# A change to a kernel

A Trainium2 kernel in raw Bass. Each change is traced through the code before it is run; then its result is given, and at the end why.

## The inputs

From the reference program:

~~~python
kernel_name = 'mk_adaln_d1_jaxref_r4_543b01'
~~~

The reference program's inputs, by name, type and shape:

~~~text
L0_attn_x: float32 [8, 512, 256]
L0_attn_norm_w: float32 [256]
L0_attn_W_in: float32 [256, 1024]
L0_attn_conv_w: float32 [512, 1, 4]
L0_attn_conv_b: float32 [512]
L0_attn_W_x: float32 [512, 96]
L0_attn_W_dt: float32 [64, 512]
L0_attn_b_dt: float32 [512]
L0_attn_A_log: float32 [512, 16]
L0_attn_D_skip: float32 [512]
L0_attn_W_out: float32 [512, 256]
L0_ffn_Wg: float32 [256, 8]
L0_ffn_gamma: float32 [8, 256]
L0_ffn_beta: float32 [8, 256]
L0_ffn_W1: float32 [8, 256, 1024]
L0_ffn_b1: float32 [8, 1024]
L0_ffn_W2: float32 [8, 1024, 256]
L0_ffn_b2: float32 [8, 256]
L0_c: float32 [8, 256]
L0_wmod: float32 [256, 1536]
~~~

## The kernel

This version passes the check below. Parts that the changes do not touch are left out, as marked.

~~~python
import concourse.bass as bass
from concourse import mybir
from contextlib import ExitStack
F32 = mybir.dt.float32
U32 = mybir.dt.uint32
I32 = mybir.dt.int32
ALU = mybir.AluOpType
ACT = mybir.ActivationFunctionType
AX = mybir.AxisListType
NB, L, D = 8, 512, 256
DIN, NS, R, K = 512, 16, 64, 4
E, F = 8, 1024
P = 128
NTOK = NB * L
CH = DIN // P
TI = L // P
DC = D // P
FC = F // P
XD = R + 2 * NS
# ... lines 20 to 23 left out
BEGIN = 12
TILES = 2 * NTOK // P + E - 1
TABLES = ((0, 9), (9, 32), (41, TILES - 41))
XR, YR = 5, 4
UNITS = NS * CH
PAD = K - 1
# ... lines 30 to 35 left out
def adaln_kernel(nc, x, norm_w, W_in, conv_w, conv_b, W_x, W_dt, b_dt, A_log, D_skip, W_out,
                 Wg, gamma, beta, W1, b1, W2, b2, cT, wmod, out):
# ... lines 38 to 40 left out
    b_d = dram("b_d", (NB, NS, L))
# ... lines 42 to 44 left out
    with ctx:
        def sb(name, shape, dt=F32, stack=ctx):
            return stack.enter_context(nc.sbuf_tensor(name, shape, dt))
        def sem(name):
            return ctx.enter_context(nc.semaphore(name))
        ident = sb("ident", [P, P])
        tab = sb("tile_table", [1, 2, TILES], I32)
        psum = ctx.enter_context(nc.psum_tensor("psum", [P, 8, 512], F32))
# ... lines 53 to 59 stand in the diff
                gamma, beta, W1, b1, W2, b2)
def program(nc, ctx, sem, ident, tab, PS, T, dA, Q, MOD_PS, YT, mod_d, b_d, h_d, rows_d, out,
            x, norm_w, W_in, conv_w, conv_b, W_x, W_dt, b_dt, A_log, D_skip, W_out, Wg, cT, wmod,
            gamma, beta, W1, b1, W2, b2):
    with ExitStack() as own:
        def sb(name, shape, dt=F32):
            return own.enter_context(nc.sbuf_tensor(name, shape, dt))
# ... lines 67 to 69 left out
        wdt = wdt_b2[0:R, :]
        b2row = wdt_b2[R:R + 1, :].rearrange("p (r d) -> p r d", r=2)
        wout = sb("wout", [P, CH, D])
        wg = sb("wg", [P, DC, E])
        nw = sb("nw", [P, DC])
        cw = sb("cw", [P, CH, K])
        cb = sb("cb", [P, CH])
        bdt = sb("bdt", [P, CH])
# ... lines 78 to 82 left out
        hmod = sb("hmod", [P, TI, D])
        hres = sb("hres", [P, TI, D])
        modp_flat = sb("modp", [P, 2 * D + 4])
        modp = modp_flat[:, 0:2 * D].rearrange("p (m d) -> p m d", m=2)
        modo = sb("modo", [P, 4, D])
        xn = sb("xn", [P, TI, D])
        xnT = sb("xnT", [P, DC, L])
# ... lines 90 to 96 left out
        xd = xn[0:XD, 2:4, :].rearrange("p i d -> p (i d)")
# ... lines 98 to 106 left out
        xin, xres = xf, x1
# ... lines 108 to 111 left out
        xgT = sb("xgT", [P, DC, P])
# ... lines 113 to 120 left out
        b2_sb = brep[:, :, :].rearrange("p s l -> p (s l)").rearrange("p (e d) -> p e d", d=D)
# ... lines 122 to 126 left out
        cols = sb("cols", [P, 2, FC + 2 * DC])
# ... lines 128 to 130 left out
        prod = sb("prod", [P, 2 * TI, E])
# ... lines 132 to 136 left out
        zeros = sb("zeros", [P, P])
        ones = sb("ones", [P, P])
# ... lines 139 to 157 left out
        rs1 = sb("rs1", [P, NB * TI])
        nb1 = sb("nb1", [P, NB * TI])
        tmp1 = sb("tmp1", [P, NB * TI])
        ssq = sb("ssq", [P, TI])
        sc = sb("sc", [P, TI, E])
        top = sb("top", [P, TI, 8])
        tix = sb("tix", [P, TI, 8], U32)
        tif = sb("tif", [P, TI, 2])
# ... lines 166 to 172 stand in the diff
        def two_of(t):
# ... lines 174 to 180 stand in the diff
        s_relu0 = sem("first_softplus_relu")
        s_sp0 = sem("first_softplus_parts")
        s_dt0 = sem("first_dt_halves")
        s_u0 = sem("first_u_halves")
        s_modps = sem("mod_ps")
        s_m8 = sem("mod_rows_copied")
# ... lines 187 to 190 left out
        s_xin = sem("x_loaded")
        s_modp = sem("modp_loaded")
# ... lines 193 to 198 left out
        s_ln1r = sem("ln1_rstd")
        s_hn = sem("x_normalised")
        s_h = sem("h_ready")
        s_sq = sem("square_sums")
        s_rms = sem("rms_rstd")
        s_xn = sem("xn_ready")
        s_xntp = sem("xnT_ps")
        s_xnt0 = sem("xnT_first_chunk_ready")
        s_xnt = sem("xnT_ready")
# ... lines 208 to 219 left out
        s_dtp = sem("dt_ps")
# ... lines 221 to 225 left out
        s_dA = sem("dA_ready")
# ... lines 227 to 253 left out
        s_act = sem("act_links")
# ... lines 255 to 273 left out
        s_cl = [sem(f"tile_columns_loaded{i}") for i in range(2)]
# ... lines 275 to 277 left out
        s_txt = sem("tile_x_ready")
        s_idx = sem("tile_ids_ready")
        s_thp = sem("tile_h_ps")
# ... lines 281 to 287 left out
        s_b2 = sem("b2_of_all_loaded")
# ... lines 289 to 292 left out
        X0_PS = PS[:, 0:4, :]
# ... lines 294 to 339 left out
        def hl(t):
            first = 0 if t % 2 else 2
            return PS[:, first:first + 2, :].rearrange("p b (f t) -> p (b f) t", t=P)
        def xl(t):
            if t == BEGIN:
                at = Q[:, XB, 0:D]
            elif t == BEGIN + 1:
                at = PS[:, 0, 0:D]
            else:
                at = PS[:, 6 + t % 2, D:2 * D]
# ... lines 350 to 353 left out
            if t == TABLES[2][0]:
                eng.wait_ge(s_tab, 3)
            return eng.value_load(tab[0:1, 0, t:t + 1], min_val=0, max_val=E - 1)
# ... lines 357 to 365 stand in the diff
                             (wg[:, :, :], Wg.rearrange("(k p) n -> p k n", p=P))):
                sp.dma_start(dst, src).then_inc(s_w, 16)
            sp.wait_ge(s_modr, 1)
            sp.dma_start(mod_d[:, 0:2 * D], m8[:, 0:2 * D]).then_inc(s_modst, 16)
            sp.wait_ge(s_modst, 16)
            def mod_rows(n, first, count, dst):
                rows = mod_d[bass.ds(n, 1), first * D:(first + count) * D]
                return dict(out=dst.rearrange("p m d -> p (m d)"), in_=rows.to_broadcast([P, count * D]))
            def rows(t, n):
                return t[bass.ds(n * L, L), :].rearrange("(i p) d -> p i d", p=P)
            def load(n):
                after(sp, s_base, n - 3)
                after(sp, s_xh, n - 3)
                sp.wait_ge(s_h, n)
                sp.dma_start(xin[:, :, :], rows(x, n)).then_inc(s_xin, 16)
                sp.dma_start(**mod_rows(n, 0, 2, modp[:, :, :])).then_inc(s_modp, 16)
            def store_h(n):
                sp.wait_ge(s_h, n + 1)
                sp.dma_start(rows(h_d, n), hmod[:, :, :]).then_inc(s_hst, 16)
# ... lines 385 to 388 left out
            def load_mod(n):
                after(sp, s_base, n)
                sp.dma_start(**mod_rows(n, 2, 4, modo[:, :, :])).then_inc(s_oload, 16)
# ... lines 392 to 394 left out
            def load_gate(n):
                after(sp, s_sc, 16 * 2 * TI * n)
                for i in range(TI):
                    sp.dma_start(xrow[:, i, D + 2:XW], mod_d[n:n + 1, 5 * D:6 * D].to_broadcast([P, D])).then_inc(s_gl, 16)
            def load_brep(n, s):
# ... lines 400 to 402 left out
                sp.dma_start(brep[:, s % 4, :], b_d[bass.ds(n, 1), s, :].to_broadcast([P, L])).then_inc(s_br[s % 4], 16)
# ... lines 404 to 408 left out
            def tile_rows(t):
# ... lines 410 to 413 left out
                elif t >= LATE:
                    sp.wait_ge(s_h, NB)
                row = sp.value_load(tab[0:1, 1, t:t + 1], min_val=0, max_val=E * EROWS)
                sp.dma_start(xg(t), rows_d[bass.ds(row, P), :]).then_inc(s_xl[buffer_of(t)], 16)
# ... lines 418 to 420 left out
                sp.dma_start(cols[:, r, 0:FC], b1[:, bass.ds(e * FC, FC)]).then_inc(s_cl[r], 16)
                sp.dma_start(cols[:, r, FC:FC + DC], gamma[:, bass.ds(e * DC, DC)]).then_inc(s_cl[r], 16)
                sp.dma_start(cols[:, r, FC + DC:], beta[:, bass.ds(e * DC, DC)]).then_inc(s_cl[r], 16)
                after(sp, s_ty1, t - 1)
                sp.dma_start(b2row[:, r, :], b2[:, bass.ds(e * D, D)]).then_inc(s_bl[r], 16)
            def tile_pieces(t, which):
                e = expert_of(t)
                for k in which:
# ... lines 429 to 433 left out
                    half = slice((k % 2) * 512, (k % 2 + 1) * 512)
# ... lines 435 to 441 left out
            def late_rows(t):
# ... lines 443 to 454 left out
                sp.dma_start(xgl(t), rows_d[bass.ds(row, P), :]).then_inc(s_cx[i % XR], 16)
            def late_w1(t):
                if t < BEGIN + 2:
                    for g in range(4 * BEGIN - 5, 4 * BEGIN):
                        if slot_of(g) in ((1, 2) if t == BEGIN else (3, 4)):
                            sp.wait_ge(*piece_read(g))
                else:
                    sp.wait_ge(s_thp, 2 * (t - 2) + 2)
                e = expert_of(t)
                sp.dma_start(w1_of[t % 2], W1[bass.ds(e, 1), :, :].rearrange("a (k p) f -> p (a k) f", p=P)).then_inc(s_w1[t % 2], 16)
            def all_w2(e):
                sp.dma_start(w2_sb[:, e, :, :], W2[e].rearrange("(k p) d -> p k d", p=P)).then_inc(s_we, 16)
# ... lines 467 to 482 stand in the diff
                store_h(1)
            def body(n, p, has_o, has_p, has_r):
                t = 2 * (n - 3)
                for s in range(NS):
# ... lines 487 to 497 left out
                    if n == 7 and s == 5:
# ... lines 499 to 504 left out
                        sp.dma_start(b1_sb[:, :], b1).then_inc(s_small, 16)
# ... lines 506 to 539 left out
            def epilogue():
# ... lines 541 to 543 left out
                load_mod(NB - 1)
                load_x(NB - 1)
                first_columns(BEGIN)
                late_w1(BEGIN)
# ... lines 548 to 567 stand in the diff
                sp.wait_ge(s_st, 16 * TILES)
                sp.wait_ge(s_bast, 16 * NB)
            sequences(prologue, body, epilogue)
        @block.gpsimd
        def _(pool):
            pool.memset(mhalf[:, :], -0.5)
            pool.memset(mone[:, :], -1.0)
            pool.memset(ones[:, :], 1.0)
            pool.memset(used[:, :], 0.0)
            pool.memset(zeros[:, :], 0.0)
            for k in range(2):
                pool.memset(last_of[:, k:k + 1], float(TABLES[k][1] - 1))
# ... lines 580 to 598 left out
            def rstd_on(s, count, which, src, add, ready):
                nc.gpsimd.tensor_tensor(tmp[:, which, :], src, add, ALU.add).then_inc(s, 1)
                pool.wait_ge(s, count)
                return nc.gpsimd.tensor_tensor(rs[:, which, :], tmp[:, which, :], mhalf[:, 0:TI], ALU.pow).then_inc(ready, 1)
            def shift_on(s, count, which, ready):
                nc.gpsimd.tensor_tensor(nb[:, which, :], mv[:, which, :, 0], mone[:, 0:TI], ALU.mult).then_inc(s, 1)
                pool.wait_ge(s, count)
                nc.gpsimd.tensor_tensor(nb[:, which, :], nb[:, which, :], rs[:, which, :], ALU.mult).then_inc(ready, 1)
            def ln1(first, count, group):
                at = slice(first * TI, (first + count) * TI)
                many = slice(0, count * TI)
                pool.wait_ge(s_ln1, first + count)
                nc.gpsimd.tensor_tensor(tmp1[:, at], mv1[:, at, 1], eps[:, 0, many], ALU.add).then_inc(pl1, 1)
                nc.gpsimd.tensor_tensor(nb1[:, at], mv1[:, at, 0], mone[:, many], ALU.mult).then_inc(pl1, 1)
                pool.wait_ge(pl1, 3 * group + 2)
                nc.gpsimd.tensor_tensor(rs1[:, at], tmp1[:, at], mhalf[:, many], ALU.pow).then_inc(pl1, 1)
                pool.wait_ge(pl1, 3 * group + 3)
# ... lines 616 to 623 stand in the diff
            def rms(n):
                pool.wait_ge(s_sq, n + 1)
                rstd_on(pr, n + 1, 3, ssq[:, :], eps[:, 0, 0:TI], s_rms)
            def gate(n, p, chunks=range(CH)):
                pool.wait_ge(s_zs, n + 1)
                for c in chunks:
                    pool.wait_ge(s_g, n * CH + c + 1)
                    nc.gpsimd.tensor_tensor(gT[:, c, :], gT[:, c, :], sz[p][:, c, :], ALU.mult).then_inc(s_gate, 1)
# ... lines 632 to 635 left out
            def o_scale(n):
                pool.wait_ge(s_x1n, n + 1)
                nc.gpsimd.tensor_tensor(xf[:, :, :], xf[:, :, :], modo[:, 2, :].unsqueeze(1).to_broadcast([P, TI, D]), ALU.mult).then_inc(ol, 1)
            def o_shift(n):
                pool.wait_ge(ol, 8 * n + 4)
                nc.gpsimd.tensor_tensor(xf[:, :, :], xf[:, :, :], modo[:, 1, :].unsqueeze(1).to_broadcast([P, TI, D]), ALU.add).then_inc(s_xfm, 1)
# ... lines 642 to 647 left out
            def base_gate(n):
# ... lines 649 to 651 left out
                nc.gpsimd.tensor_tensor(gated_rows(n), xf[:, :, :], modo[:, 3, :].unsqueeze(1).to_broadcast([P, TI, D]), ALU.mult).then_inc(ol, 1)
            def base_sum(n):
                pool.wait_ge(ol, 8 * n + 8)
                nc.gpsimd.tensor_tensor(x1[:, :, :], x1[:, :, :], gated_rows(n), ALU.add).then_inc(s_base, 1)
            def token_mask(n):
                pool.wait_ge(s_oh, n + 1)
                after(pool, s_cntp, n)
                nc.gpsimd.tensor_tensor(mask[:, :, :], ohs[:, 0, :, :], ohs[:, 1, :, :], ALU.add).then_inc(s_mask, 1)
            def positions(n):
# ... lines 661 to 663 left out
                nc.gpsimd.tensor_tensor(by_k, cnt_sb[:, 0:TI, :].unsqueeze(1).to_broadcast([P, 2, TI, E]), ohs[:, :, :, :],
                                        ALU.mult).then_inc(s_pos, 1)
                nc.gpsimd.tensor_copy(xrow[:, :, D + 1], ids[:, n * TI:(n + 1) * TI]).then_inc(s_ids, 1)
                pool.wait_ge(s_pos, 5 * n + 1)
                nc.gpsimd.tensor_tensor(prod[:, :, 0:4], prod[:, :, 0:4], prod[:, :, 4:8], ALU.add).then_inc(s_pos, 1)
                pool.wait_ge(s_pos, 5 * n + 2)
                nc.gpsimd.tensor_tensor(prod[:, :, 0:2], prod[:, :, 0:2], prod[:, :, 2:4], ALU.add).then_inc(s_pos, 1)
                pool.wait_ge(s_pos, 5 * n + 3)
                nc.gpsimd.tensor_tensor(prod[:, :, 0], prod[:, :, 0], prod[:, :, 1], ALU.add).then_inc(s_pos, 1)
                pool.wait_ge(s_pos, 5 * n + 4)
                nc.gpsimd.tensor_copy(slots[:, :], prod[:, :, 0]).then_inc(s_pos, 1)
# ... lines 675 to 712 left out
            def choose(k):
                first, count = TABLES[k]
# ... lines 715 to 720 left out
                if k < 2:
                    nc.gpsimd.tensor_tensor(taken[:, :], rk[:, :], last_of[:, k:k + 1].to_broadcast([P, E]), ALU.subtract).then_inc(s_took, 1)
                nc.gpsimd.tensor_tensor(sel(k), rk[:, :].unsqueeze(2).to_broadcast([P, E, count]),
                                        jrow[:, 0:count].unsqueeze(1).to_broadcast([P, E, count]), ALU.subtract).then_inc(s_sel, 1)
            def chosen(k):
                first, count = TABLES[k]
                pool.wait_ge(s_sel, 4 * k + 3)
                nc.gpsimd.tensor_tensor(sel(k), sel(k), av[:, :].unsqueeze(2).to_broadcast([P, E, count]), ALU.mult).then_inc(s_sel, 1)
                if k < 2:
                    pool.wait_ge(s_took, 5 * k + 3)
                    nc.gpsimd.tensor_tensor(taken[:, :], taken[:, :], av[:, :], ALU.mult).then_inc(s_took, 1)
                    pool.wait_ge(s_took, 5 * k + 4)
                    nc.gpsimd.tensor_tensor(used[:, :], used[:, :], taken[:, :], ALU.add).then_inc(s_took, 1)
            def tile_out(t):
# ... lines 735 to 738 left out
                pool.indirect_dma_start(out, bass.IndirectOffsetOnAxis(ap=idx[:, t % 2:t % 2 + 1], axis=0),
                                        ysb[:, :], None, bounds_check=NTOK - 1, oob_is_err=False, compute_op=ALU.add).then_inc(s_st, 16)
            def late_out(t):
# ... lines 742 to 745 left out
                pool.indirect_dma_start(out, bass.IndirectOffsetOnAxis(ap=token[:, i % XR:i % XR + 1], axis=0),
                                        ysl[:, i % YR, :], None, bounds_check=NTOK - 1, oob_is_err=False, compute_op=ALU.add).then_inc(s_st, 16)
            def inputs(n, p, s, has_before, chunks=range(CH)):
                if chunks[0] == 0:
                    pool.wait_ge(s_br[s % 4], 16 * (n * (NS // 4) + s // 4 + 1))
                for c in chunks:
                    i = n * UNITS + s * CH + c
                    if s == 0 and has_before and c == 0:
                        pool.wait_ge(s_u, n)
                    if s == 0 and not has_before and c % 2 == 0:
                        pool.wait_ge(s_u0, c // 2 + 1)
# ... lines 757 to 762 stand in the diff
                p_mod(1)
                ln1(2, 2, 2)
            def body(n, p, has_o, has_p, has_r):
# ... lines 766 to 855 left out
                        send_rows(NB - 1, 1)
                    if t in (29, 30, 31):
                        pads_out(range(3 * (t - 29), 3 * (t - 28)))
# ... lines 859 to 871 stand in the diff
                    act.dma_start(xrow[:, i, D + 2:XW], mod_d[n:n + 1, 5 * D:6 * D].to_broadcast([P, D])).then_inc(s_gl, 16)
            def store_base(n):
                act.wait_ge(s_base, n + 1)
                act.dma_start(out[n * L:(n + 1) * L, :].rearrange("(i p) d -> p i d", p=P), x1[:, :, :]).then_inc(s_bast, 16)
            def mod_copy(j):
                act.wait_ge(s_modps, j + 1)
                nc.scalar.activation(m8[:, j * 512:(j + 1) * 512], MOD_PS[0:NB, j, :], ACT.Copy).then_inc(s_m8, 1)
            def decay_rates():
                nc.scalar.activation(aneg[:, :, :], aneg[:, :, :], ACT.Exp).then_inc(s_aexp, 1)
                act.wait_ge(s_aexp, 1)
                nc.scalar.activation(aneg[:, :, :], aneg[:, :, :], ACT.Copy, scale=-1.0).then_inc(s_aexp, 1)
                act.wait_ge(s_aexp, 2)
            def normalise(dst, src, which, tiles=range(TI)):
                for i in tiles:
                    last = nc.scalar.activation(dst[:, i, :], src[:, i, :], ACT.Identity, bias=nb[:, which, i:i + 1],
                                                scale=rs[:, which, i:i + 1])
                return last
            def p_norm(n, src, group, at):
                act.wait_ge(s_ln1r, group + 1)
                after(act, s_hst, 16 * n)
                after(act, s_xn, n)
                for i in range(TI):
                    last = nc.scalar.activation(hmod[:, i, :], src[:, i, :], ACT.Identity, bias=nb1[:, at(i)], scale=rs1[:, at(i)])
                last.then_inc(s_hn, 1)
            def p_norm_loaded(n, group):
                act.wait_ge(s_xin, 16 * n)
                p_norm(n, xin, group, lambda i: slice(n * TI + i, n * TI + i + 1))
            def squares(n, tiles):
                if tiles[0] == 0:
                    act.wait_ge(s_h, n + 1)
                    after(act, s_xntp, n)
                    after(act, s_bst, 16 * n if n >= 2 else 0)
                for i in tiles:
                    last = nc.scalar.activation(xn[:, i, :], hmod[:, i, :], ACT.Square, scale=float(D) ** -0.5, accum_out=ssq[:, i:i + 1])
                if tiles[-1] == TI - 1:
                    last.then_inc(s_sq, 1)
# ... lines 908 to 914 left out
            def norm_t(n, c):
                act.wait_ge(s_xntp, n + 1)
                nc.scalar.activation(xnT[:, c, :], Q[:, c, :], ACT.Copy, scale=nw[:, c:c + 1]).then_inc(s_xnt if c else s_xnt0, 1)
            def conv_in(n, p, c, bank):
                act.wait_ge(s_xip, n * CH + c + 1)
                nc.scalar.activation(xc[p][:, c, :], Q[:, bank, :], ACT.Identity, bias=cb[:, c:c + 1],
                                     scale=cw[:, c, PAD:K]).then_inc(s_xi, 1)
# ... lines 922 to 934 left out
            def xd_copy(n):
                act.wait_ge(s_xdp, n + 1)
                after(act, s_bst, 16 * n)
                nc.scalar.activation(xd[:, :], Q[0:XD, XB, :], ACT.Copy).then_inc(s_xd, 1)
                act.wait_ge(s_xd, n + 1)
                act.dma_start(b_d[n:n + 1, :, :].rearrange("a s l -> (a s) l"), xd[R:R + NS, :]).then_inc(s_bst, 16)
            def c_copy(n, p):
                act.wait_ge(s_cp, n + 1)
                nc.scalar.activation(ct[:, p, :, :], Q[:, XB, 0:TI * XD].rearrange("p (i n) -> p i n", i=TI)[:, :, R + NS:XD],
                                     ACT.Copy).then_inc(s_c, 1)
# ... lines 945 to 968 left out
            def decays(n, p, s, chunks, has_before):
                for c in chunks:
# ... lines 971 to 976 left out
                    nc.scalar.activation(dA[:, i % DA_RING, :], dt[p][:, c, :], ACT.Exp,
                                         scale=aneg[:, c, s:s + 1]).then_inc(s_dA, 1)
# ... lines 979 to 997 left out
            def count_in(n):
# ... lines 999 to 1001 left out
                nc.scalar.activation(cnt_sb[:, :, :], Q[:, XB, 0:(TI + 1) * E].rearrange("p (i e) -> p i e", e=E), ACT.Copy).then_inc(s_cnt, 1)
            def full_tiles(k):
# ... lines 1004 to 1006 left out
                nc.scalar.activation(full[:, :], full[:, :], ACT.Relu, bias=1.0, scale=-1.0).then_inc(s_full, 1)
            def rank_in(k, bank):
                act.wait_ge(s_rkp, k + 1)
                nc.scalar.activation(rk[:, :], Q[:, bank, 0:E], ACT.Copy).then_inc(s_rk, 1)
            def one_hots(k):
                act.wait_ge(s_sel, 4 * k + 1)
                nc.scalar.activation(sel(k), sel(k), ACT.Abs).then_inc(s_sel, 1)
# ... lines 1014 to 1017 left out
                nc.scalar.activation(sel(k), sel(k), ACT.Relu, bias=1.0, scale=-1.0).then_inc(s_sel, 1)
                if k < 2:
                    act.wait_ge(s_took, 5 * k + 2)
                    nc.scalar.activation(taken[:, :], taken[:, :], ACT.Relu, bias=1.0, scale=-1.0).then_inc(s_took, 1)
            def table_in(k, bank):
                first, count = TABLES[k]
                act.wait_ge(s_tabp, k + 1)
                nc.scalar.activation(tab[0:1, :, first:first + count],
                                     Q[0:1, bank, 0:128].rearrange("p (a j) -> p a j", a=2)[:, :, 0:count], ACT.Copy).then_inc(s_tab, 1)
            def tile_xin(t):
                r = t % 2
                act.wait_ge(s_txp, t + 1)
                act.wait_ge(s_cl[r], 48 * (t // 2 + 1))
                after(act, s_st, 16 * (t - 1))
                bank = banks(t)[0]
                for k in range(DC):
                    last = nc.scalar.activation(xgT[:, k, :], bank[:, k * P:(k + 1) * P], ACT.Identity,
                                                bias=cols[:, r, FC + DC + k:FC + DC + k + 1], scale=cols[:, r, FC + k:FC + k + 1])
                last.then_inc(s_txt, 1)
                tile_id(t)
            def tile_id(t):
                r = t % 2
                act.wait_ge(s_txp, t + 1)
                after(act, s_st, 16 * (t - 1))
                nc.scalar.activation(idx[:, r:r + 1], xg(t)[:, D + 1:D + 2], ACT.Copy).then_inc(s_idx, 1)
# ... lines 1043 to 1051 stand in the diff
                last.then_inc(s_txt, 1)
            def first_hin(t):
                r = t % 2
                act.wait_ge(s_thp, 2 * t + 2)
                act.wait_ge(s_typ, t - 1)
                for f in range(FC):
                    last = nc.scalar.activation(hT_late[r][:, f, :], hl(t)[:, f, :], ACT.Relu, bias=cols[:, r, f:f + 1])
                last.then_inc(s_th, 2)
            def tile_hin(t, half):
                r = t % 2
                act.wait_ge(s_thp, 2 * t + half + 1)
# ... lines 1063 to 1065 left out
                    act.wait_ge(s_hst, 16 * NB)
                bank = banks(t)[1 + half]
                for f in range(FC // 2):
                    g = half * (FC // 2) + f
# ... lines 1070 to 1082 stand in the diff
                def conv_first(c):
                    act.wait_ge(s_xip, c + 1)
                    nc.scalar.activation(xc[0][:, c, :], X0_PS[:, c, :], ACT.Identity, bias=cb[:, c:c + 1],
                                         scale=cw[:, c, PAD:K]).then_inc(s_xi, 1)
                def silu_first(c):
                    act.wait_ge(s_tap, PAD * (c + 1))
                    nc.scalar.activation(xc[0][:, c, :], xc[0][:, c, :], ACT.Silu).then_inc(s_xc0, 1)
                def z_first(c):
                    act.wait_ge(s_zp, c + 1)
                    nc.scalar.activation(sz[0][:, c, :], Z0_PS[c], ACT.Copy).then_inc(s_z, 1)
# ... lines 1093 to 1095 left out
                conv_first(2)
                silu_first(1)
                conv_first(3)
                silu_first(2)
# ... lines 1100 to 1109 stand in the diff
                        nc.scalar.activation(u[0][:, c, :], X0_PS[:, c, :], ACT.Abs, bias=bdt[:, c:c + 1]).then_inc(s_act, 1)
                        act.wait_ge(s_act, 2 * c + 1)
                        nc.scalar.activation(u[0][:, c, :], u[0][:, c, :], ACT.Exp, scale=-1.0).then_inc(s_act, 1)
# ... lines 1113 to 1118 stand in the diff
                t = 2 * (n - 3)
                for s in range(NS):
                    decays(n, p, s, (0,), has_o)
# ... lines 1122 to 1219 left out
                    if has_r and s == 14:
                        squares(n + 2, range(TI))
                    if n == 6 and s == 15:
                        tile_hin(t + 1, 0)
                        tile_hin(t + 1, 1)
            def epilogue():
# ... lines 1226 to 1232 stand in the diff
                scores_in(NB - 1)
                o_xhat(NB - 1, range(TI))
                store_base(NB - 1)
# ... lines 1236 to 1238 left out
                rank_in(2, OB)
                one_hots(2)
                table_in(2, XB)
# ... lines 1242 to 1256 stand in the diff
                    for i in range(TI):
                        last = nc.tensor.transpose(Q[:, c, i * P:(i + 1) * P], xn[:, i, c * P:(c + 1) * P], ident[:, :])
                last.then_inc(s_xntp, 1)
            def in_proj_x(n, c, bank, taps):
# ... lines 1261 to 1263 left out
                for k in range(DC):
                    if c == 0 and k == 1:
                        pe.wait_ge(s_xnt, n + 1)
                    last = nc.tensor.matmul(Q[:, bank, :], win[:, k, c * P:(c + 1) * P], xnT[:, k, :],
# ... lines 1268 to 1290 left out
            def dt_proj(n, c):
# ... lines 1292 to 1295 left out
                nc.tensor.matmul(Q[:, BANK[c], :], wdt[:, c * P:(c + 1) * P], xd[0:R, :],
                                 start=True, stop=True).then_inc(s_dtp, 1)
# ... lines 1298 to 1326 left out
            def out_proj(n, projected, i):
# ... lines 1328 to 1333 left out
                nc.tensor.matmul(Q[:, OB, at], ident[:, :], hres[:, i, :], start=True, stop=False)
                for c in range(CH):
                    if i == 0:
                        pe.wait_ge(s_gate, n * CH + c + 1)
                    last = nc.tensor.matmul(Q[:, OB, at], gT[:, c, i * P:(i + 1) * P], wout[:, c, :], start=False, stop=(c == CH - 1))
                last.then_inc(s_op, 1)
            def xf_t(n):
                pe.wait_ge(s_xfm, n + 1)
                for c in range(DC):
                    for i in range(TI):
                        last = nc.tensor.transpose(Q[:, c, i * P:(i + 1) * P], xf[:, i, c * P:(c + 1) * P], ident[:, :])
                last.then_inc(s_xftp, 1)
            def scores(n):
                pe.wait_ge(s_xft, n + 1)
                for i in range(TI):
                    for c in range(DC):
# ... lines 1350 to 1360 stand in the diff
                def z_first(c):
                    for k in range(DC):
                        last = nc.tensor.matmul(Z0_PS[c], win[:, k, DIN + c * P:DIN + (c + 1) * P], xnT[:, k, :],
# ... lines 1364 to 1367 left out
                for c in range(CH):
                    pe.wait_ge(s_xc0, c + 1)
                    last = nc.tensor.matmul(Q[0:XD, XB, :], wx[:, c, :], xc[0][:, c, :],
                                            start=(c == 0), stop=(c == CH - 1))
# ... lines 1372 to 1382 stand in the diff
                pe.wait_ge(s_mask, n + 1)
                at = Q[:, XB, 0:(TI + 1) * E].rearrange("p (i e) -> p i e", e=E)
                nc.tensor.matmul(at, ones[0:1, :], cnt_sb[0:1, TI, :].unsqueeze(1).to_broadcast([1, TI + 1, E]),
                                 start=True, stop=False, skip_group_check=True)
                nc.tensor.matmul(at[:, 0:TI, :], lower[:, :], mask[:, :, :], start=False, stop=False, skip_group_check=True)
                for i in range(TI):
                    last = nc.tensor.matmul(at[:, i + 1:, :], ones[:, :], mask[:, i:i + 1, :].to_broadcast([P, TI - i, E]),
                                            start=False, stop=(i == TI - 1), skip_group_check=True)
                last.then_inc(s_cntp, 1)
            def rank(k, bank):
                pe.wait_ge(s_av, k + 1)
                at = Q[:, bank, 0:E]
                nc.tensor.matmul(at, lower[:, :], av[:, :], start=True, stop=False, skip_group_check=True)
                for e in range(E - 1):
                    last = nc.tensor.matmul(at[:, e + 1:], ones[:, :], av[:, e:e + 1].to_broadcast([P, E - 1 - e]),
                                            start=False, stop=(e == E - 2), skip_group_check=True)
                last.then_inc(s_rkp, 1)
            def table(k, bank):
                first, count = TABLES[k]
# ... lines 1402 to 1417 left out
            def tile_h(t, half):
                pe.wait_ge(s_txt, t + 1)
# ... lines 1420 to 1429 left out
                last.then_inc(s_thp, 1)
            def tile_y(t, half):
                bank = banks(t)[3][:, 0:D]
                pe.wait_ge(s_th, 2 * t + (half + 1 if t in LOOSE else 2))
# ... lines 1434 to 1677 left out
        def _(dve):
            own_o = sem("dve_links_o")
            count = [0]
# ... lines 1681 to 1690 left out
            def then(ins):
                steps[0] += 1
                ins.then_inc(setup, 1)
                dve.wait_ge(setup, steps[0])
# ... lines 1695 to 1748 left out
            def add_y(n, p, s, i):
                dve.wait_ge(s_tr, n * UNITS + TI * s + 2 * i + 1)
                c_s = ct[:, p, i, s:s + 1]
                if s == 0:
                    after(dve, s_base, n - 1)
                    ins = nc.vector.tensor_scalar(y[p][:, i, :], T[:, 0, :], c_s, None, ALU.mult)
                else:
                    dve.wait_ge(s_y, DT * (n * NS + s - 1) + i + 1)
                    ins = nc.vector.scalar_tensor_tensor(y[p][:, i, :], T[:, 0, :], c_s, y[p][:, i, :], ALU.mult, ALU.add)
# ... lines 1758 to 1766 left out
            def o_resid_half(n, half):
# ... lines 1768 to 1773 left out
                nc.vector.tensor_tensor(x1[:, at, :], projected, x1[:, at, :], ALU.add).then_inc(s_opr, 1)
# ... lines 1775 to 1780 left out
            def o_scores(n):
                dve.wait_ge(s_scp, n + 1)
                nc.vector.tensor_copy(sc[:, :, :], Q[:, XB, 0:TI * E].rearrange("p (i e) -> p i e", i=TI)).then_inc(s_scr, 1)
# ... lines 1784 to 1800 left out
            def o_base(n):
# ... lines 1802 to 1806 left out
                nc.vector.tensor_tensor(w2s[:, :], vd[:, 1, :], vd[:, 3, :], ALU.mult).then_inc(s_wts, 1)
            def tile_xin(t):
                r = t % 2
                dve.wait_ge(s_txp, t + 1)
                dve.wait_ge(s_cl[r], 48 * (t // 2 + 1))
                after(dve, s_thp, 2 * t)
                for k in range(DC):
                    last = nc.vector.tensor_scalar(xgT[:, k, :], banks(t)[0][:, k * P:(k + 1) * P], cols[:, r, FC + k:FC + k + 1],
                                                   cols[:, r, FC + DC + k:FC + DC + k + 1], ALU.mult, ALU.add)
                last.then_inc(s_txt, 1)
            def tile_yin(t):
                dve.wait_ge(s_typ, t + 1)
                after(dve, s_st, 16 * t)
                nc.vector.scalar_tensor_tensor(ysb[:, :], banks(t)[3][:, 0:D], xg(t)[:, D:D + 1], xg(t)[:, D + 2:XW],
                                               ALU.mult, ALU.mult).then_inc(s_yin, 1)
# ... lines 1822 to 1827 stand in the diff
                x_stats(1)
# ... lines 1829 to 1845 stand in the diff
                        late = PAD - k
                        if k > 0:
                            dve.wait_ge(s_tap, c * PAD + k)
                        nc.vector.scalar_tensor_tensor(xc[0][:, c, late:], X0_PS[:, c, 0:L - late], cw[:, c, k:k + 1],
# ... lines 1850 to 1860 stand in the diff
                    dve.wait_ge(s_dt0, half + 1)
                    nc.vector.tensor_tensor(u[0][:, at, :], dt[0][:, at, :], xc[0][:, at, :], ALU.mult).then_inc(s_u0, 1)
            def body(n, p, has_o, has_p, has_r):
# ... lines 1864 to 1915 left out
            def late_xin(t):
                i = t - BEGIN
                e = expert_on(dve, t)
                dve.wait_ge(s_txp, t + 1)
                after(dve, s_thp, 2 * (t - 2) + 2)
                for k in range(DC):
                    at = bass.ds(e * DC + k, 1)
                    last = nc.vector.tensor_scalar(xgT_of[t % 2][:, k, :], xl(t)[:, k, :], gam[:, at], bet[:, at], ALU.mult, ALU.add)
                last.then_inc(s_txt, 1)
            def late_hin(t):
                e = expert_on(dve, t)
                dve.wait_ge(s_thp, 2 * t + 2)
                dve.wait_ge(s_typ, t - 1)
                for f in range(FC):
                    last = nc.vector.tensor_scalar(hT_late[t % 2][:, f, :], hl(t)[:, f, :], b1_sb[:, bass.ds(e * FC + f, 1)], 0.0,
                                                   ALU.add, ALU.max)
                last.then_inc(s_th, 2)
            def late_yin(t):
# ... lines 1934 to 1939 left out
                nc.vector.tensor_tensor(ysl[:, i % YR, :], PS[:, 6 + t % 2, 0:D],
                                        b2_sb[:, bass.ds(e, 1), :].rearrange("p a d -> p (a d)"), ALU.add).then_inc(s_yb, 1)
                dve.wait_ge(s_yb, i + 1)
                nc.vector.scalar_tensor_tensor(ysl[:, i % YR, :], ysl[:, i % YR, :], xgl(t)[:, D:D + 1], xgl(t)[:, D + 2:XW],
                                               ALU.mult, ALU.mult).then_inc(s_yin, 1)
# ... lines 1945 to 1960 stand in the diff
                    if t == 17:
                        o_resid_half(NB - 1, 1)
                        o_resid(NB - 1)
# ... lines 1964 to 1970 left out
                late_yin(TILES - 1)
# ... lines 1972 to 2009 left out
~~~

## The check

Each version is built for the chip and then run in the instruction-level simulator with its race detector on. The run must end, and the outputs must be finite and agree with the reference within bounds. A version can fail by a data race, a semaphore race, a deadlock, NaN or inf, wrong values, a read of memory that it has not written, or a refusal by the build. The simulator fills memory that was never written with NaN and refuses most reads of bytes that still belong to an earlier tile.

## Change 1, to the kernel above

~~~diff
--- before.py
+++ after.py
@@ -53,7 +53,7 @@
         T = psum[:, 0:2, :]
         dA = psum[:, 2:4, :]
         Q = psum[:, 4:6, :]
-        MOD_PS = psum[:, 5:8, :]
+        MOD_PS = psum[:, 1:4, :]
         YT = psum[:, 4:8, :]
         program(nc, ctx, sem, ident, tab, psum, T, dA, Q, MOD_PS, YT, mod_d, b_d, h_d, rows_d, out,
                 x, norm_w, W_in, conv_w, conv_b, W_x, W_dt, b_dt, A_log, D_skip, W_out, Wg, cT, wmod,
@@ -166,7 +166,8 @@
         vd = sb("vd", [P, 4, TI])
         spare = sb("spare", [P, 1])
         eps = sb("eps", [P, 2, 4 * TI])
-        cts = xn[:, 0, 0:DC * NB].rearrange("p (k b) -> p k b", k=DC)
+        c0 = xgT[:, :, :]
+        cts = prod[:, 0:DC, :]
         wmod_sb = w2_sb[:, 6:8, :, :].rearrange("p a k d -> p (a k d)")[:, 0:DC * 6 * D].rearrange("p (k n) -> p k n", k=DC)
         m8 = w2_sb[0:NB, 3, :, :].rearrange("p k d -> p (k d)")[:, 0:6 * D]
         m8n = gT[0:NB, 0, 0:2 * D].rearrange("p (a d) -> p a d", a=2)
@@ -174,7 +175,13 @@
             return [t[1][:, 2 * k:2 * k + 2, :].rearrange("p c l -> p (c l)").rearrange("p (i d) -> p i d", d=D) for k in range(2)]
         xs_of = [xin[:, :, :], two_of(xc)[0], *two_of(u), *two_of(dt), *two_of(sz)]
         s_w = sem("weights_loaded")
-        s_ct = sem("c_loaded")
+        s_ct = sem("c_and_first_modulation_loaded")
+        s_wm = sem("other_modulation_loaded")
+        s_cb = sem("c_of_first_spread")
+        s_m0 = sem("modulation_of_first_ps")
+        s_hn0 = sem("first_x_halves_normalised")
+        s_h0 = sem("first_h_halves")
+        s_xn0 = sem("first_xnT_chunk")
         s_id = sem("ident_steps")
         s_csilu = sem("c_silu")
         s_xc0 = sem("first_xc_chunks")
@@ -357,9 +364,10 @@
         block = own.enter_context(nc.Block())
         @block.sync
         def _(sp):
+            sp.dma_start(xin[:, :, :], x[0:L, :].rearrange("(i p) d -> p i d", p=P)).then_inc(s_xin, 16)
             sp.dma_start(cts, cT.rearrange("(k p) b -> p k b", p=P)).then_inc(s_ct, 16)
-            sp.dma_start(wmod_sb, wmod.rearrange("(k p) n -> p k n", p=P)).then_inc(s_ct, 16)
-            sp.dma_start(xin[:, :, :], x[0:L, :].rearrange("(i p) d -> p i d", p=P)).then_inc(s_xin, 16)
+            sp.dma_start(wmod_sb[:, :, 0:2 * D], wmod[:, 0:2 * D].rearrange("(k p) n -> p k n", p=P)).then_inc(s_ct, 16)
+            sp.dma_start(wmod_sb[:, :, 2 * D:], wmod[:, 2 * D:].rearrange("(k p) n -> p k n", p=P)).then_inc(s_wm, 16)
             sp.dma_start(xs_of[1], x[L:2 * L, :].rearrange("(i p) d -> p i d", p=P)).then_inc(s_x1st, 16)
             for dst, src in ((nw[:, :], norm_w), (cw[:, :, :], conv_w), (cb[:, :], conv_b), (bdt[:, :], b_dt),
                              (dsk[:, :], D_skip), (aneg[:, :, :], A_log),
@@ -467,16 +475,14 @@
             def first_columns(t):
                 e = expert_of(t)
                 after(sp, s_th, 2 * t - 2)
-                if t == BEGIN:
-                    sp.dma_start(cols[:, t % 2, 0:FC], b1[:, bass.ds(e * FC, FC)]).then_inc(s_cl[t % 2], 16)
+                sp.dma_start(cols[:, t % 2, 0:FC], b1[:, bass.ds(e * FC, FC)]).then_inc(s_cl[t % 2], 16)
                 sp.dma_start(cols[:, t % 2, FC:FC + DC], gamma[:, bass.ds(e * DC, DC)]).then_inc(s_cl[t % 2], 16)
                 sp.dma_start(cols[:, t % 2, FC + DC:], beta[:, bass.ds(e * DC, DC)]).then_inc(s_cl[t % 2], 16)
             def prologue():
-                sp.dma_start(**mod_rows(0, 0, 2, modp[:, :, :])).then_inc(s_modp, 16)
+                sp.dma_start(**mod_rows(1, 0, 2, modp[:, :, :])).then_inc(s_modp, 16)
                 for n in range(2, NB):
                     sp.dma_start(xs_of[n], rows(x, n)).then_inc(s_xst, 16)
                 store_h(0)
-                sp.dma_start(**mod_rows(1, 0, 2, modp[:, :, :])).then_inc(s_modp, 16)
                 sp.wait_ge(s_modr, 2)
                 sp.dma_start(mod_d[:, 2 * D:6 * D], m8[:, 2 * D:6 * D]).then_inc(s_modst, 16)
                 sp.wait_ge(s_modst, 32)
@@ -548,20 +554,20 @@
                 late_rows(BEGIN)
                 sp.wait_ge(s_dBu, NB * UNITS)
                 all_w2(5)
-                sp.dma_start(b2_sb, b2.to_broadcast([P, E * D])).then_inc(s_b2, 16)
                 for t in (BEGIN + 1, BEGIN + 2, BEGIN + 4):
                     late_rows(t)
                 sp.wait_ge(s_dA, NB * UNITS)
                 all_w2(4)
                 late_w1(BEGIN + 1)
-                first_columns(BEGIN + 1)
                 sp.wait_ge(s_tr, NB * UNITS - TI)
                 all_w2(6)
                 sp.wait_ge(s_tr, NB * UNITS)
                 all_w2(7)
+                late_w1(BEGIN + 2)
+                sp.dma_start(b2_sb, b2.to_broadcast([P, E * D])).then_inc(s_b2, 16)
                 late_rows(BEGIN + 3)
                 for t in range(BEGIN, TILES):
-                    if t + 2 < TILES:
+                    if BEGIN < t and t + 2 < TILES:
                         late_w1(t + 2)
                     if t > BEGIN and t - 1 + XR < TILES:
                         late_rows(t - 1 + XR)
@@ -616,8 +622,8 @@
                 nc.gpsimd.tensor_tensor(nb1[:, at], nb1[:, at], rs1[:, at], ALU.mult).then_inc(s_ln1r, 1)
             def p_mod(n):
                 h = hmod[:, :, :]
-                pool.wait_ge(s_hn, n + 1)
-                pool.wait_ge(s_modp, 16 * (n + 1))
+                pool.wait_ge(s_hn, n)
+                pool.wait_ge(s_modp, 16 * n)
                 nc.gpsimd.tensor_tensor(h, h, modp[:, 1, :].unsqueeze(1).to_broadcast([P, TI, D]), ALU.mult).then_inc(pl, 1)
                 pool.wait_ge(pl, n)
                 nc.gpsimd.tensor_tensor(h, h, modp[:, 0, :].unsqueeze(1).to_broadcast([P, TI, D]), ALU.add).then_inc(s_h, 1)
@@ -757,6 +763,9 @@
                     after(pool, s_scan, i - RING + 1)
                     nc.gpsimd.tensor_tensor(dBu[:, i % RING, :], u[p][:, c, :], brep[:, s % 4, :], ALU.mult).then_inc(s_dBu, 1)
             def prologue():
+                pool.wait_ge(s_csilu, 1)
+                nc.gpsimd.tensor_tensor(c0, ones[:, :].unsqueeze(1).to_broadcast([P, DC, P]), cts[:, :, 0:1].to_broadcast([P, DC, P]),
+                                        ALU.mult).then_inc(s_cb, 1)
                 ln1(0, 1, 0)
                 ln1(1, 1, 1)
                 rms(0)
@@ -859,13 +868,13 @@
             sequences(prologue, body, epilogue)
         @block.scalar
         def _(act):
+            nc.scalar.preload_act_table_set("silu_and_others")
+            act.wait_ge(s_ct, 32)
+            nc.scalar.activation(cts, cts, ACT.Silu).then_inc(s_csilu, 1)
             for dst, src in ((win[:, :, :], W_in.rearrange("(k p) n -> p k n", p=P)),
                              (wx[:, :, :], W_x.rearrange("(k p) n -> p k n", p=P)),
                              (wdt[:, :], W_dt), (wout[:, :, :], W_out.rearrange("(k p) n -> p k n", p=P))):
                 act.dma_start(dst, src).then_inc(s_w, 16)
-            nc.scalar.preload_act_table_set("silu_and_others")
-            act.wait_ge(s_ct, 32)
-            nc.scalar.activation(cts, cts, ACT.Silu).then_inc(s_csilu, 1)
             def load_gate(n):
                 act.wait_ge(s_sc, 16 * 2 * TI * n)
                 for i in range(TI):
@@ -1043,9 +1052,8 @@
             def first_xin(t):
                 r = t % 2
                 act.wait_ge(s_txp, t + 1)
-                act.wait_ge(s_cl[r], 48 * (t // 2) + (48 if t == BEGIN else 32))
-                if t == BEGIN:
-                    act.wait_ge(s_thp, 2 * t)
+                act.wait_ge(s_cl[r], 48 * (t // 2 + 1))
+                act.wait_ge(s_thp, 2 * t)
                 for k in range(DC):
                     last = nc.scalar.activation(xgT_of[r][:, k, :], xl(t)[:, k, :], ACT.Identity,
                                                 bias=cols[:, r, FC + DC + k:FC + DC + k + 1], scale=cols[:, r, FC + k:FC + k + 1])
@@ -1070,13 +1078,24 @@
                     last = nc.scalar.activation(hT(t)[:, g, :], bank[:, f * P:(f + 1) * P], ACT.Relu, bias=cols[:, r, g:g + 1])
                 last.then_inc(s_th, 1)
             def prologue():
+                act.wait_ge(s_xin, 16)
+                act.wait_ge(s_ln1r, 1)
+                for i in range(TI):
+                    ins = nc.scalar.activation(hmod[:, i, :], xin[:, i, :], ACT.Identity, bias=nb1[:, i:i + 1], scale=rs1[:, i:i + 1])
+                    if i % 2:
+                        ins.then_inc(s_hn0, 1)
                 mod_copy(0)
-                act.wait_ge(s_xin, 16)
-                p_norm(0, xin, 0, lambda i: slice(i, i + 1))
+                for half in range(2):
+                    act.wait_ge(s_h0, half + 1)
+                    for i in (2 * half, 2 * half + 1):
+                        last = nc.scalar.activation(xn[:, i, :], hmod[:, i, :], ACT.Square, scale=float(D) ** -0.5, accum_out=ssq[:, i:i + 1])
+                last.then_inc(s_sq, 1)
                 mod_copy(1)
                 mod_copy(2)
-                squares(0, range(TI))
                 norm(0)
+                act.wait_ge(s_w, 16 * 11)
+                act.wait_ge(s_xntp, 1)
+                nc.scalar.activation(xnT[:, 1, :], Q[:, 1, :], ACT.Copy, scale=nw[:, 1:2]).then_inc(s_xnt, 1)
                 act.wait_ge(s_x1st, 16)
                 p_norm(1, xs_of[1], 1, lambda i: slice(TI + i, TI + i + 1))
                 act.wait_ge(s_w, 16 * 11)
@@ -1100,10 +1119,9 @@
                 act.wait_ge(s_modst, 32)
                 silu_first(3)
                 exps_again()
+                xd_copy(0)
                 z_first(0)
                 decay_rates()
-                xd_copy(0)
-                c_copy(0, 0)
                 for half in range(2):
                     for c in (2 * half, 2 * half + 1):
                         act.wait_ge(s_dtp, c + 1)
@@ -1113,6 +1131,7 @@
                     act.wait_ge(s_act, 4 * half + 4)
                     nc.scalar.activation(u[0][:, 2 * half:2 * half + 2, :], u[0][:, 2 * half:2 * half + 2, :], ACT.Ln,
                                          bias=1.0).then_inc(s_sp0, 1)
+                c_copy(0, 0)
                 for c in range(1, CH):
                     z_first(c)
             def body(n, p, has_o, has_p, has_r):
@@ -1226,7 +1245,6 @@
                 times_c(NB - 1, 1, NS - 1, 0)
                 first_xin(BEGIN)
                 times_c(NB - 1, 1, NS - 1, 1)
-                first_xin(BEGIN + 1)
                 first_hin(BEGIN)
                 load_gate(NB - 1)
                 o_norm(NB - 1, range(TI))
@@ -1242,15 +1260,20 @@
             sequences(prologue, body, epilogue)
         @block.tensor
         def _(pe):
+            pe.wait_ge(s_ct, 32)
+            pe.wait_ge(s_cb, 1)
+            for k in range(DC):
+                last = nc.tensor.matmul(PS[:, 0, :], c0[:, k, :], wmod_sb[:, k, 0:2 * D], start=(k == 0), stop=(k == DC - 1))
+            last.then_inc(s_m0, 1)
             pe.wait_ge(s_csilu, 1)
             for j in range(3):
+                if j == 1:
+                    pe.wait_ge(s_wm, 16)
                 for k in range(DC):
                     last = nc.tensor.matmul(MOD_PS[0:NB, j, :], cts[:, k, :], wmod_sb[:, k, j * 512:(j + 1) * 512],
                                             start=(k == 0), stop=(k == DC - 1))
                 last.then_inc(s_modps, 1)
             pe.wait_ge(s_id, 3)
-            pe.wait_ge(s_w, 16 * 11)
-            pe.wait_ge(s_m8, 3)
             def norm_t(n):
                 pe.wait_ge(s_xn, n + 1)
                 for c in range(DC):
@@ -1350,11 +1373,20 @@
                         last = nc.tensor.matmul(Q[:, XB, i * E:(i + 1) * E], xfT[:, c, i * P:(i + 1) * P], wg[:, c, :],
                                                 start=(c == 0), stop=(c == DC - 1))
                 last.then_inc(s_scp, 1)
+            def warm_up(count):
+                for i in range(count):
+                    nc.tensor.matmul(PS[:, 7, :], zeros[:, :], ones[:, :].unsqueeze(1).to_broadcast([P, TI, P]), start=True, stop=True)
             def prologue():
+                warm_up(8)
                 norm_t(0)
-                pe.wait_ge(s_xnt, 1)
+                warm_up(2)
+                pe.wait_ge(s_w, 16 * 11)
+                pe.wait_ge(s_m8, 3)
+                pe.wait_ge(s_xn0, 1)
                 for c in range(CH):
                     for k in range(DC):
+                        if c == 0 and k == 1:
+                            pe.wait_ge(s_xnt, 1)
                         last = nc.tensor.matmul(X0_PS[:, c, :], win[:, k, c * P:(c + 1) * P], xnT[:, k, :],
                                                 start=(k == 0), stop=(k == DC - 1))
                     last.then_inc(s_xip, 1)
@@ -1372,11 +1404,9 @@
                 last.then_inc(s_xdp, 1)
                 pe.wait_ge(s_tap, CH * PAD)
                 pe.wait_ge(s_xd, 1)
-                for c in range(2):
+                for c in range(CH):
                     nc.tensor.matmul(X0_PS[:, c, :], wdt[:, c * P:(c + 1) * P], xd[0:R, :], start=True, stop=True).then_inc(s_dtp, 1)
                 c_t(0)
-                for c in range(2, CH):
-                    nc.tensor.matmul(X0_PS[:, c, :], wdt[:, c * P:(c + 1) * P], xd[0:R, :], start=True, stop=True).then_inc(s_dtp, 1)
                 pe.wait_ge(s_c, 1)
                 z_first(3)
             def counts(n):
@@ -1822,6 +1852,15 @@
             def prologue():
                 dve.wait_ge(s_xin, 16)
                 x_stats(0)
+                dve.wait_ge(s_m0, 1)
+                for half in range(2):
+                    dve.wait_ge(s_hn0, half + 1)
+                    h = hmod[:, 2 * half:2 * half + 2, :]
+                    then(nc.vector.scalar_tensor_tensor(h, PS[:, 0, D:2 * D].unsqueeze(1).to_broadcast([P, 2, D]), 1.0, h, ALU.add, ALU.mult))
+                    nc.vector.tensor_tensor(h, PS[:, 0, 0:D].unsqueeze(1).to_broadcast([P, 2, D]), h, ALU.add).then_inc(s_h0, 1)
+                    if half == 1:
+                        dve.wait_ge(s_h0, 2)
+                        nc.vector.memset(spare[:, :], 0.0).then_inc(s_h, 1)
                 dve.wait_ge(s_m8, 1)
                 nc.vector.tensor_scalar(m6[:, 1, :], m6[:, 1, :], 1.0, None, ALU.add).then_inc(s_modr, 1)
                 dve.wait_ge(s_x1st, 16)
@@ -1829,17 +1868,10 @@
                 dve.wait_ge(s_m8, 3)
                 then(clamped(2))
                 then(nc.vector.tensor_scalar(m6[:, 4, :], m6[:, 4, :], 1.0, None, ALU.add))
-                dve.wait_ge(s_hn, 1)
-                dve.wait_ge(s_modp, 16)
-                h = hmod[:, :, :]
-                then(nc.vector.tensor_tensor(h, h, modp[:, 1, :].unsqueeze(1).to_broadcast([P, TI, D]), ALU.mult))
-                nc.vector.tensor_tensor(h, h, modp[:, 0, :].unsqueeze(1).to_broadcast([P, TI, D]), ALU.add).then_inc(s_h, 1)
                 clamped(5).then_inc(s_modr, 1)
                 dve.wait_ge(s_w, 16 * 11)
                 dve.wait_ge(s_xntp, 1)
-                for c in range(DC):
-                    last = nc.vector.tensor_scalar(xnT[:, c, :], Q[:, c, :], nw[:, c:c + 1], None, ALU.mult)
-                last.then_inc(s_xnt, 1)
+                nc.vector.tensor_scalar(xnT[:, 0, :], Q[:, 0, :], nw[:, 0:1], None, ALU.mult).then_inc(s_xn0, 1)
                 for c in range(CH):
                     dve.wait_ge(s_xi, c + 1)
                     for k in range(PAD):
@@ -1850,11 +1882,11 @@
                                                        xc[0][:, c, late:], ALU.mult, ALU.add).then_inc(s_tap, 1)
                 x_stats(2)
                 x_stats(3)
-                for c in range(CH):
-                    dve.wait_ge(s_act, 2 * c + 1)
-                    nc.vector.tensor_scalar(dt[0][:, c, :], X0_PS[:, c, :], bdt[:, c:c + 1], 0.0, ALU.add, ALU.max).then_inc(s_relu0, 1)
-                dve.wait_ge(s_relu0, CH)
                 for half in range(2):
+                    for c in (2 * half, 2 * half + 1):
+                        dve.wait_ge(s_act, 2 * c + 1)
+                        nc.vector.tensor_scalar(dt[0][:, c, :], X0_PS[:, c, :], bdt[:, c:c + 1], 0.0, ALU.add, ALU.max).then_inc(s_relu0, 1)
+                    dve.wait_ge(s_relu0, 2 * half + 2)
                     at = slice(2 * half, 2 * half + 2)
                     dve.wait_ge(s_sp0, half + 1)
                     nc.vector.tensor_tensor(dt[0][:, at, :], dt[0][:, at, :], u[0][:, at, :], ALU.add).then_inc(s_dt0, 1)
@@ -1945,16 +1977,19 @@
             def epilogue():
                 tile_yin(BEGIN - 1)
                 dve.wait_ge(s_small, 48)
+                dve.wait_ge(s_txt, BEGIN + 1)
+                late_xin(BEGIN + 1)
                 o_skip(NB - 1, 1)
                 late_xin(BEGIN + 2)
                 dve.wait_ge(s_th, 2 * BEGIN + 2)
                 late_hin(BEGIN + 1)
+                late_xin(BEGIN + 3)
                 dve.wait_ge(s_b2, 16)
                 late_yin(BEGIN)
                 for t in range(BEGIN + 2, TILES):
-                    if t + 1 < TILES:
-                        late_xin(t + 1)
                     late_hin(t)
+                    if t + 2 < TILES:
+                        late_xin(t + 2)
                     late_yin(t - 1)
                     if t == 15:
                         o_resid_half(NB - 1, 0)
~~~

### Trace

1. The diff in order.
 - `MOD_PS`: banks 5..7 become banks 1..3.
 - `cts` moves from `xn` to `prod[:, 0:DC, :]`; new `c0` is `xgT`; new semaphores `s_wm`, `s_cb`, `s_m0`, `s_hn0`, `s_h0`, `s_xn0`.
 - Sync start: `xin` first, `wmod` in two DMAs (`s_ct`, `s_wm`). `first_columns` always loads b1. The prologue drops the row-0 `modp` load.
 - Sync epilogue: `first_columns(BEGIN + 1)` goes, `late_w1(BEGIN + 2)` moves up, the `b2_sb` load moves down.
 - Pool: `p_mod` counts drop by one; `c0` is built.
 - Act: Silu before the weight DMAs; `first_xin` waits; a prologue by halves; `xnT` chunk 1 on Act; `xd_copy` earlier, `c_copy` later; `first_xin(BEGIN + 1)` goes.
 - PE: a `c0` matmul into bank 0; `warm_up` in bank 7; later `s_w`/`s_m8` waits; four dt matmuls before `c_t(0)`.
 - DVE: modulation from bank 0; `xnT` chunk 0; softplus by halves; epilogue reorder.

2. New operands. `cts` is [128, 2, 8], since `prod` has last size E = 8 = NB. `c0` is [128, 2, 128], SBUF only, legal on Pool. The matmul gives 128 partitions × 512 fp32, one bank, with `start` at k = 0. In `scalar_tensor_tensor(h, PS..., 1.0, h, ALU.add, ALU.mult)` only one tensor input is PSUM, as the Trainium skill's PSUM page requires. The result is (scale + 1)·h, then plus shift from columns 0:D. That equals the removed computation on rows 1 and 0.

3. Who writes first? `s_ct` reaches 32 from the cT and first wmod DMAs. Silu waits for 32, Pool for `s_csilu` 1, PE for `s_cb` 1. For j = 1, 2 PE waits for `s_wm` 16. `ones` and `zeros` are Pool memsets ahead of `c0`; the setup lines between are left out, and `pe.wait_ge(s_id, 3)` stands before `warm_up`. Later writers of `prod` and `xgT` belong to the routing and tile stages, past the whole prologue chain.

4. Are banks 0..3 free before `X0_PS`? The `MOD_PS` reads end with `s_m8` 3, for which PE waits. DVE reads bank 0 before its `s_xn0` increment, and PE waits for `s_xn0` 1. `norm_t(0)` writes banks 4 and 5, no longer part of `MOD_PS`. `warm_up` writes bank 7, which nothing reads before PE rewrites it. Closed.

5. Counts. `s_modp` reaches 16 by the row-1 load, `s_hn` 1 by `p_norm(1)`, so `p_mod(1)` waits for 1 and 16. Can `p_mod(1)` meet the `s_h` 1 wait of `store_h(0)`? `p_norm(1)` has `after(act, s_hst, 16 * n)`, which needs `store_h(0)` done. Closed by that line.

6. Prologue cycle? DVE stats(0) → Pool `ln1` → Act `s_hn0` → DVE `s_h0` → Act squares → Pool `rms` → `norm(0)` → PE transposes. Pool's `ln1(1, 1, 1)` needs `x_stats(1)`, which needs only `s_m8` 1 and `s_x1st`. `mod_copy(0)` precedes Act's `s_h0` wait. No cycle. DVE reads Q chunk 0 and Act chunk 1: different banks.

7. PE and Act near `c_t(0)`. All four dt matmuls follow `s_tap` 12 and `s_xd` 1. Act takes `s_dtp` 1..4, then `c_copy` takes `s_cp`; PE's `s_c` wait and `z_first(3)` follow. Act's `z_first(3)` is after `c_copy`. No cycle.

8. DVE softplus by halves. Before, relus c = 0..3 all ran, then `wait_ge(s_relu0, CH)`, then half 0 incremented `s_dt0`. So `s_dt0` ≥ 1 implied that banks 0..3 had been read. Now:
 - half 0: relu c = 0, 1; `s_relu0` 2; `s_sp0` 1; dt add → `s_dt0` = 1; then `u` → `s_u0` = 1.
 - half 1: only now does relu c = 2 read `X0_PS[:, 2, :]`, which is psum bank 2, and c = 3 bank 3.
 Each relu waits for `s_act` 2c + 1, so Abs on that bank is done; that pair is ordered.

9. Who writes bank 2 next? `dA = psum[:, 2:4, :]`. Act's first body action is `decays(n, p, s, (0,), has_o)` with n = 0, s = 0, c = 0, so i = 0, and it writes `dA[:, i % DA_RING, :]` with index 0: bank 2. What orders it after DVE's relu c = 2? Act's own prologue tail is Ln for half 1, `c_copy(0, 0)`, `z_first(1..3)`. These wait for `s_dtp`, `s_act`, `s_cp`, `s_zp`, raised by PE or Act; none needs DVE beyond the taps.

10. The remaining candidate is the wait inside `decays`, whose lines 971 to 976 are left out. The body reads `dt[0][:, 0, :]`, so it must wait for at least `s_dt0` 1. The sister function on Pool has `if s == 0 and not has_before and c % 2 == 0:` with `s_u0, c // 2 + 1`, and `decays` takes the same `has_before`. A wait in that form gives `s_dt0` ≥ 1 for c = 0, which no longer covers relu c = 2. A wait for 2, or on `s_relu0`, would cover it. The printed lines do not settle which stands there, but no printed line orders the pair.

11. Effect under the weaker wait: the Act write to bank 2 and the DVE read of bank 2 are unordered, and the ring wait on `s_scan` is empty at i = 0. The PSUM page calls two engines on one bank × quadrant a collision, and the overwritten bytes would also feed dt. PE's T writes to banks 0 and 1 come after a DVE scan, which is behind all relus, so those are ordered.

12. Epilogue. `dve.wait_ge(s_txt, BEGIN + 1)` orders Act's increment before `late_xin(BEGIN + 1)`, which uses `gam`/`bet` under `s_small` 48. So the dropped columns of BEGIN + 1 have no printed reader: `late_hin` uses `b1_sb`. `late_w1(BEGIN + 2)` waits for `s_thp` 26, which needs only W1 and x of tile 12, both issued earlier. `b2_sb` follows it and `late_yin(BEGIN)` waits for `s_b2`.

13. Loop: DVE now runs `late_hin(t)`, `late_xin(t + 2)`, `late_yin(t - 1)`. At t = 14, `late_xin(16)` needs `s_txp` 17 and `s_thp` 30, before yin(13). If PE's transpose of tile 16 waited for yin(13) this would stop; PE's late lines are left out, so this stays open. The last trips are guarded by `t + 2 < TILES`.

14. Weighing. The modulation, counts and prologue order close. The strongest finding is the lost order between DVE's relu of chunk 2 and Act's first write of `dA` in bank 2, which formerly followed from `s_dt0` 1. It is met at the start of sequence 0 and would be reported as a race, including a PSUM bank conflict. A second, weaker risk is a hang in the late tile loop. The forecast is a data race, tempered by the unprinted wait in `decays`.

Verdict before the run: it fails with a data race (chance of passing: 42 in 100).

### Result

The version failed with a data race.

~~~text
PsumBankConflict: PSUM bank conflict (core 0): Activation WRITE(psum) and the earlier DVE READ(psum) both use PSUM bank 2, partitions 0-31, and nothing orders them: the earlier instruction is DVE instruction #73 and engine Activation is only synchronized with DVE instructions through #71.
Prior Instruction I-19805 : DVE TensorScalarPtr wait:S[act_links]>=5 out=[dt.float32@w2_sb_set+1024:[[16384, 128], [1, 512]]] in=[dt.float32@psum_set+1024:[[4096, 128], [1, 512]], dt.float32@bdt_set+2:[[4, 128], [1, 1]], 0] op0=AluOpType.add reverse0=False op1=AluOpType.max reverse1=False apply_transpose=False is_tensor_scalar_addr=False is_scalar_tensor_tensor=False is_tensor_tensor_scan=False negate_second_output=False  update:S[first_softplus_relu]++1
Current Instruction I-6001 : ACT Activation wait:S[first_dt_halves]>=1 out=[dt.float32@psum_set+1024:[[4096, 128], [1, 512]]] in=[dt.float32@w2_sb_set:[[16384, 128], [1, 512]], 0, dt.float32@aneg_set:[[64, 128], [1, 1]], 0] func=ActivationFunctionType.Exp  update:S[dA_ready]++1
~~~

## Trying a fix

Steps 8 to 10 found this. DVE #73, waiting `act_links` >= 5, is the relu of chunk 2, reading bank 2. I-6001 is `decays` writing `dA` after only `first_dt_halves` >= 1, hence #71. A repair must order all four relus before `dA`; one `s_relu0` wait covers both banks.

~~~diff
--- before.py
+++ after.py
@@ -1135,4 +1135,5 @@
                 for c in range(1, CH):
                     z_first(c)
+                act.wait_ge(s_relu0, CH)
             def body(n, p, has_o, has_p, has_r):
                 t = 2 * (n - 3)
~~~

Act now enters the body only after the four relus have read banks 0 to 3, so its first `dA` writes to banks 2 and 3 are ordered. The relus need only `s_act` up to 7 and `s_sp0` 1, both raised earlier by Act, so no cycle arises and the split by halves stays. The remaining risk is the late tile loop, where `late_xin(t + 2)` now precedes `late_yin(t - 1)` against PE lines that are not printed. Chance of passing: 77 in 100.

The patched version passed the check.

The run confirms that the wait for all four relus removes the conflict and that the tile loop ends; the patched version was not run on a chip. The patch cures the fault by real order. It gives up any overlap of the first `decays` with half 1's relus. "all four relus" is more than a repair must order: "`dA = psum[:, 2:4, :]`" meets only chunks 2 and 3. "The relus need only" omits `s_relu0` 2 and DVE's earlier waits.

## Why change 1 failed

The rule comes from the message and the Trainium skill's PSUM page: two engines on one bank and quadrant need an order. Before the change, `dve.wait_ge(s_relu0, CH)` stood ahead of the first `s_dt0` increment, so that count covered banks 0 to 3. The page says that the chip neither arbitrates nor stalls, raises `PSUM_COLLISION` and returns wrong data; without overlap, an early Exp would overwrite the dt input.

The trace in hindsight. Steps 8 to 10 decided it. The message settles the doubt in step 10, which inferred the wait from Pool's sister function, because the lines in `decays` were left out.

Step 6 is false in "`x_stats(1)`, which needs only `s_m8` 1 and `s_x1st`". On DVE it also stands behind `s_m0` 1, `s_hn0` 2 and `s_h0` 2; none of these needs it, so there is still no cycle. Step 12 is too narrow in "needs only W1 and x of tile 12": `s_thp` 26 comes after `first_xin(BEGIN)`, which also waits for the tile's columns in `s_cl` and for `s_thp` 24. Sync issues those columns earlier, in `first_columns(BEGIN)`.

Steps 11 (ring wait, `T` writes) and 13 rested on left-out lines. The patched version keeps the tile loop of step 13 and its run ended, so there is no hang there.

To carry over. When work before a semaphore increment is split or moved behind it, list every access that the old increment covered, and check each one that it no longer covers against the engines that wait for that count and use the same memory, through another name too; in PSUM, compare by bank and quadrant.
